# Synchronisation of the FFN weight-scale computation in a hand-scheduled gated cross-attention and ternary-FFN kernel

A Trainium2 kernel in raw Bass, reviewed for correctness before it was run.

## The reference

~~~python
import numpy as np
import jax
import jax.numpy as jnp
def _softmax(x, axis=-1):
    return jax.nn.softmax(x, axis=axis)
def _gelu(x):
    return jax.nn.gelu(x, approximate=True)
def _silu(x):
    return jax.nn.silu(x)
def _sigmoid(x):
    return jax.nn.sigmoid(x)
def _layernorm(x, axis=-1, eps=1e-05):
    m = jnp.mean(x, axis=axis, keepdims=True)
    v = jnp.var(x, axis=axis, keepdims=True)
    return (x - m) / jnp.sqrt(v + eps)
def _scatter_add(tgt, idx, src, axis=0):
    return tgt.at[idx].add(src)
def _segment_sum(src, seg, n):
    return jax.ops.segment_sum(src, seg, n)
kernel_name = 'mk_flamingo_gated_d1_seqx_r8_68a506'
def setup_inputs(seed: int=0):
    np.random.seed(seed)
    _w = jnp.asarray
    def _rec_inputs():
        import jax
        import jax.numpy as jnp
        _rk = jax.random.key(seed)
        x = -0.0002928 + 1 * jax.random.normal(jax.random.fold_in(_rk, 1), (8, 128, 256), jnp.float32)
        _lenS = 128 - jax.random.randint(jax.random.fold_in(_rk, 7), (8,), 0, max(1, 128 // 4) + 1, jnp.int32)
        _lenS2 = 128 - jax.random.randint(jax.random.fold_in(_rk, 8), (8,), 0, max(1, 128 // 4) + 1, jnp.int32)
        _ctx_2048P = jax.random.normal(jax.random.fold_in(_rk, 11), (8, 16, 256), jnp.float32)
        _ctx_2048c = jax.random.dirichlet(jax.random.fold_in(_rk, 511), 0.3 * jnp.ones((16,), jnp.float32), (8, 128))
        _ctx_2048t = jnp.einsum('bsk,bkd->bsd', _ctx_2048c, _ctx_2048P)
        _ctx_2048t = _ctx_2048t * jax.lax.rsqrt(jnp.mean(jnp.square(_ctx_2048t)) + 1e-12) * 0.953939
        ctx_2048 = -1.39393e-06 + 0.999914 * (_ctx_2048t + 0.3 * jax.random.normal(jax.random.fold_in(_rk, 611), (8, 128, 256), jnp.float32))
        _validS = jnp.arange(128)[None, :] < _lenS[:, None]
        _validS2 = jnp.arange(128)[None, :] < _lenS2[:, None]
        _causal = jnp.tril(jnp.ones((128, 128), dtype=bool))
        mask_Bx1x2048_fk1 = jnp.where(jnp.ones((8, 1, 256), dtype=bool), 1.0, 0.0).astype(jnp.float32)
        _g = jax.random.normal(jax.random.fold_in(_rk, 9001), (2, 1), jnp.float32)
        _g = jnp.sign(_g) * jnp.maximum(jnp.abs(_g), 1.0) + (_g == 0) * 1.0
        g_xattn = _g[0]
        g_ffn = _g[1]
        return (x, ctx_2048, mask_Bx1x2048_fk1, g_xattn, g_ffn)
    x, ctx_2048, mask_Bx1x2048_fk1, g_xattn, g_ffn = _rec_inputs()
    def _L0_xattn_setup():
        import math
        import jax, jax.numpy as jnp
        import numpy as np
        SIZE = 128
        HEADS = 16
        HEAD_DIM = SIZE // HEADS
        B, T, S = (2, 256, 256)
        NEG = 1000000.0
        key = jax.random.key(seed)
        ks = jax.random.split(key, 10)
        target = jax.random.normal(ks[0], (B, SIZE, T), dtype=jnp.float32)
        source = jax.random.normal(ks[1], (B, SIZE, S), dtype=jnp.float32)
        target_mask = (jax.random.uniform(ks[2], (B, 1, T)) > 0.1).astype(jnp.float32)
        source_mask = (jax.random.uniform(ks[3], (B, 1, S)) > 0.1).astype(jnp.float32)
        scale = 1.0 / math.sqrt(SIZE)
        Wq = jax.random.normal(ks[4], (SIZE, SIZE), dtype=jnp.float32) * scale
        Wk = jax.random.normal(ks[5], (SIZE, SIZE), dtype=jnp.float32) * scale
        Wv = jax.random.normal(ks[6], (SIZE, SIZE), dtype=jnp.float32) * scale
        bq = jax.random.normal(ks[7], (SIZE,), dtype=jnp.float32) * 0.01
        bk = jax.random.normal(ks[8], (SIZE,), dtype=jnp.float32) * 0.01
        bv = jax.random.normal(ks[9], (SIZE,), dtype=jnp.float32) * 0.01
        return {'target': target, 'source': source, 'target_mask': target_mask, 'source_mask': source_mask, 'Wq': Wq, 'bq': bq, 'Wk': Wk, 'bk': bk, 'Wv': Wv, 'bv': bv}
    _L0_xattn_all = _L0_xattn_setup()
    _L0_xattn_in = {k: v for k, v in _L0_xattn_all.items() if k in ('Wq', 'bq', 'Wk', 'bk', 'Wv', 'bv')}
    del _L0_xattn_all
    def _L0_ffn_setup():
        import jax, jax.numpy as jnp
        import numpy as np
        D_MODEL = 256
        D_FF = 1024
        def _act_quant(x):
            scale = 127.0 / jnp.clip(jnp.max(jnp.abs(x), axis=-1, keepdims=True), 1e-05)
            xq = jnp.clip(jnp.round(x * scale), -128.0, 127.0) / scale
            return x + jax.lax.stop_gradient(xq - x)
        def _weight_quant(w):
            scale = 1.0 / jnp.clip(jnp.mean(jnp.abs(w)), 1e-05)
            wq = jnp.clip(jnp.round(w * scale), -1.0, 1.0) / scale
            return w + jax.lax.stop_gradient(wq - w)
        def _bitlinear(x, w):
            return jnp.einsum('bsd,fd->bsf', _act_quant(x), _weight_quant(w))
        key = jax.random.key(seed)
        k_x, k_w1, k_w2 = jax.random.split(key, 3)
        x = jax.random.normal(k_x, (4, 512, D_MODEL), dtype=jnp.float32)
        W1 = jax.random.normal(k_w1, (D_FF, D_MODEL), dtype=jnp.float32) / np.sqrt(D_MODEL)
        W2 = jax.random.normal(k_w2, (D_MODEL, D_FF), dtype=jnp.float32) / np.sqrt(D_FF)
        return {'x': x, 'W1': W1, 'W2': W2}
    _L0_ffn_all = _L0_ffn_setup()
    _L0_ffn_in = {k: v for k, v in _L0_ffn_all.items() if k in ('W1', 'W2')}
    del _L0_ffn_all
    return {'x': x, 'ctx_2048': ctx_2048, 'mask_Bx1x2048_fk1': mask_Bx1x2048_fk1, 'g_xattn': g_xattn, 'g_ffn': g_ffn, 'L0_xattn_Wq': _L0_xattn_in['Wq'], 'L0_xattn_bq': _L0_xattn_in['bq'], 'L0_xattn_Wk': _L0_xattn_in['Wk'], 'L0_xattn_bk': _L0_xattn_in['bk'], 'L0_xattn_Wv': _L0_xattn_in['Wv'], 'L0_xattn_bv': _L0_xattn_in['bv'], 'L0_ffn_W1': _L0_ffn_in['W1'], 'L0_ffn_W2': _L0_ffn_in['W2']}
def reference(x, ctx_2048, mask_Bx1x2048_fk1, g_xattn, g_ffn, L0_xattn_Wq, L0_xattn_bq, L0_xattn_Wk, L0_xattn_bk, L0_xattn_Wv, L0_xattn_bv, L0_ffn_W1, L0_ffn_W2):
    import jax
    import jax.numpy as jnp
    def _L0_xattn_ref(target, source, target_mask, source_mask, Wq, bq, Wk, bk, Wv, bv):
        import math
        import jax, jax.numpy as jnp
        import numpy as np
        SIZE = 128
        HEADS = 16
        HEAD_DIM = SIZE // HEADS
        B, T, S = (2, 256, 256)
        NEG = 1000000.0
        b, _, t = target.shape
        s = source.shape[-1]
        q = jnp.einsum('oc,bct->bot', Wq, target) + bq[None, :, None]
        k = jnp.einsum('oc,bcs->bos', Wk, source) + bk[None, :, None]
        v = jnp.einsum('oc,bcs->bos', Wv, source) + bv[None, :, None]
        q = q.reshape(b, HEADS, HEAD_DIM, t)
        k = k.reshape(b, HEADS, HEAD_DIM, s)
        v = v.reshape(b, HEADS, HEAD_DIM, s)
        dot = jnp.einsum('bhdt,bhds->bhts', q, k) / math.sqrt(HEAD_DIM)
        mask = target_mask[:, :, :, None] * source_mask[:, :, None, :]
        dot = mask * dot - (1.0 - mask) * NEG
        amap = jax.nn.softmax(dot, axis=-1) * mask
        out = jnp.einsum('bhts,bhds->bhdt', amap, v)
        return out.reshape(b, HEADS * HEAD_DIM, t)
    def _L0_ffn_ref(x, W1, W2):
        import jax, jax.numpy as jnp
        import numpy as np
        D_MODEL = 256
        D_FF = 1024
        def _act_quant(x):
            scale = 127.0 / jnp.clip(jnp.max(jnp.abs(x), axis=-1, keepdims=True), 1e-05)
            xq = jnp.clip(jnp.round(x * scale), -128.0, 127.0) / scale
            return x + jax.lax.stop_gradient(xq - x)
        def _weight_quant(w):
            scale = 1.0 / jnp.clip(jnp.mean(jnp.abs(w)), 1e-05)
            wq = jnp.clip(jnp.round(w * scale), -1.0, 1.0) / scale
            return w + jax.lax.stop_gradient(wq - w)
        def _bitlinear(x, w):
            return jnp.einsum('bsd,fd->bsf', _act_quant(x), _weight_quant(w))
        h = jax.nn.silu(_bitlinear(x, W1))
        return _bitlinear(h, W2)
    x = x + jnp.tanh(g_xattn[0]) * _L0_xattn_ref(_layernorm(x, axis=-1), ctx_2048, mask_Bx1x2048_fk1, mask_Bx1x2048_fk1, L0_xattn_Wq, L0_xattn_bq, L0_xattn_Wk, L0_xattn_bk, L0_xattn_Wv, L0_xattn_bv)
    x = x + jnp.tanh(g_ffn[0]) * _L0_ffn_ref(_layernorm(x, axis=-1), L0_ffn_W1, L0_ffn_W2)
    return x
_drawn_inputs = setup_inputs
def setup_inputs(seed=0):
    import zlib
    import numpy as np
    out = dict(_drawn_inputs(seed))
    spreads = {}
    factors = {'L0_xattn_bq': 23.457, 'L0_xattn_bk': 64.0, 'L0_xattn_bv': 7.108}
    for name, (base, spread) in spreads.items():
        noise = np.random.default_rng([zlib.crc32(name.encode()), seed]).standard_normal(out[name].shape)
        drawn = base * np.exp(spread * noise) if base else spread * noise
        out[name] = jnp.asarray(drawn.astype(out[name].dtype))
    for name, factor in factors.items():
        out[name] = (out[name] * factor).astype(out[name].dtype)
    return out
~~~

## The kernel before

This version failed with a data race:

~~~text
PsumBankConflict: PSUM bank conflict (core 0): DVE READ(ps_pv) and the earlier PE WRITE(ps_pv) both use PSUM bank 6, partitions 0-31, and nothing orders them: the earlier instruction is PE instruction #14 and engine DVE is only synchronized with PE instructions through #13. Two engines may not access one 2048-byte PSUM bank within the same 32-partition quadrant at the same time, reads included and whether or not their bytes overlap (here partitions 0-127 on PE and 0-127 on DVE): the bank is one single-ported RAM per partition and the hardware does not arbitrate. On trn2 the NEFF runs to completion and NRT reports TRAINIUM_NC_ERROR_TYPE_PSUM_COLLISION (NRT_EXEC_COMPLETED_WITH_ERR, code 1004), a colliding read can return corrupted data and a colliding Activation or DVE write is mostly dropped; measured for every pairing of a PE write, an Activation read or write and a DVE read or write in one block, clean across quadrants and across banks. Order the two with a semaphore wait, or put them on different banks. (neuron-cc's scheduler fences such pairs, in a pass concourse does not run; Tile serializes the accesses to each PSUM bank.)
Prior Instruction I-1507 :  PE Matmult wait:S[w_sum]>=2 out=[dt.float32@ps_pv_set+1:[[512, 128], [1, 1]]] in=[dt.float32@wsum_set+1:[[2, 128], [1, 1]], dt.float32@ones_set:[[128, 128], [1, 128]]] start_tensor_calc=True stop_tensor_calc=True tile_size=(128, 128) tile_position=(0, 0)  update:S[w_tot]++1
[cut]
~~~

~~~python
from contextlib import ExitStack
import concourse.bass as bass
from concourse import mybir
F32 = mybir.dt.float32
BF16 = mybir.dt.bfloat16
F16 = mybir.dt.float16
ALU = mybir.AluOpType
ACT = mybir.ActivationFunctionType
AX_X = mybir.AxisListType.X
HD = 8
PARTS = 3
NEG = 1000000.0
EPS = 1e-5
ROUND = 1536.0
def gated_block(nc, x, ctx_in, mask, g_xattn, g_ffn, Wq, bq, Wk, bk, Wv, bv, W1, W2, out):
    B, C, T = x.shape
    H = C // HD
    FF = W1.shape[0]
    PAIRS = B // 2
    HP = H // 2
    SLOTS = B * HP
    QUADS = SLOTS // 2
    AHEAD = 13
    SPLIT_ROWS = PARTS * PARTS * HD
    MASK_ROW = SPLIT_ROWS
    SHIFT_ROW = 96
    K_MAX = SHIFT_ROW
    K_EXP = SHIFT_ROW + PARTS
    FC = FF // 128
    DC = T // 128
    RING = 4
    WN = float(FF * T)
    with ExitStack() as ctx:
        def sb(name, shape, dt):
            return ctx.enter_context(nc.sbuf_tensor(name, shape, dt))
        def psum(name, shape, dt):
            return ctx.enter_context(nc.psum_tensor(name, shape, dt))
        def sem(name):
            return ctx.enter_context(nc.semaphore(name))
        ps_exp = psum("ps_exp", [128, 2, 1024], F32)
        ps_max = psum("ps_max", [128, 2, 512], F32)
        ps_pv = psum("ps_pv", [128, 512], F32)
        ps_mix = psum("ps_mix", [128, 512], F32)
        x_sb = sb("x_sb", [128, B, T], F32)
        c_sb = sb("c_sb", [128, 2, 2 * T], F32)
        xn = sb("xn", [128, 2 * T], F32)
        mask_b = sb("mask_b", [128, B, T], F32)
        mask_s = sb("mask_s", [128, B, DC], F32)
        wqkv = sb("wqkv", [128, 3, 128], F32)
        wT = sb("wT", [128, 3, 128], F32)
        bias2 = sb("bias2", [128, 2], F32)
        bq_s = sb("bq_s", [128, 1], F32)
        bv_b = sb("bv_b", [128, 128], F32)
        gates = sb("gates", [128, 2], F32)
        tg = sb("tg", [128, 2], F32)
        ident = sb("ident", [128, 128], F32)
        ident16 = sb("ident16", [128, 128], F16)
        ones = sb("ones", [128, 128], F32)
        sel_o = sb("sel_o", [128, 32], F32)
        sel_s = sb("sel_s", [128, 32], F32)
        q_st = sb("q_st", [128, PAIRS, H, 2 * T], BF16)
        k_st = sb("k_st", [128, PAIRS, H, 2 * T], BF16)
        qk = sb("qk", [128, 2, 2 * T], F32)
        qk_p = sb("qk_p", [128, 2, PARTS, 2 * T], BF16)
        mrow = q_st[0:9, PAIRS - 1, H // 2:H, :].rearrange("r h t -> r (h t)").rearrange("r (o t) -> r o t", o=2)
        V_LEN = 2 * DC * H * 16
        v_aug = sb("v_aug", [128, 2, V_LEN + 16], F32)
        probs = sb("probs", [128, RING, 1024], F32)
        pv_sb = sb("pv_sb", [128, 4, T], F32)
        early = pv_sb[0:16, :, :].rearrange("p a b -> p (a b)")
        mflat = early[:, 0:256].rearrange("r (o s) -> r o s", o=2)
        mflat_p = early[:, 256:640].bitcast(BF16).rearrange("r (o i s) -> r o i s", o=2, i=PARTS)
        zero_t = early[:, 640:768].bitcast(BF16)
        one_t = early[:, 768:896].bitcast(BF16)
        stats = sb("stats", [128, 2, 6], F32)
        mv = sb("mv", [128, 2, 2], F32)
        rstd = sb("rstd", [128, 2], F32)
        minus_half = sb("minus_half", [128, 2], F32)
        mx = sb("mx", [128, 2, 2 * H], F32)
        negm = sb("negm", [H, T], F32)
        negm_p = sb("negm_p", [H, PARTS, T], BF16)
        rec = sb("rec", [128, T], F32)
        gain = sb("gain", [128, T], F32)
        att = rec
        w_nat = [k_st[:, 3, 8 * w:8 * w + 8, :].rearrange("p h t -> p (h t)").bitcast(F32) for w in range(2)]
        w_q = [q_st[:, 3, 4 * w:4 * w + 4, :].rearrange("p h t -> p (h t)").bitcast(F16) for w in range(2)]
        wsum = sb("wsum", [128, 2], F32)
        wmean = sb("wmean", [128, 2], F32)
        wscale = sb("wscale", [128, 2], F32)
        w1T = sb("w1T", [128, DC, FF], BF16)
        w2T = sb("w2T", [128, FC, T], BF16)
        h_big = [probs[:, 0:FF // 1024, :].rearrange("p a b -> p (a b)"), probs[:, 2:2 + FF // 1024, :].rearrange("p a b -> p (a b)")]
        hq = q_st[:, 0, 0:4, :].rearrange("p h t -> p (h t)").bitcast(F16).rearrange("p (i f) -> p i f", i=2)
        hT = q_st[:, 0, 4:8, :].rearrange("p h t -> p (h t)").rearrange("p (i f) -> p i f", i=2)
        y = gain
        yq = q_st[:, 0, FC, 0:T].bitcast(F16)
        yT = k_st[:, 0, 0:B, 0:T]
        sc = sb("sc", [128, B, 6], F32)
        mv2 = sb("mv2", [128, 2], F32)
        rstd2 = sb("rstd2", [128, 1], F32)
        hs = sb("hs", [128, 2, 4], F32)
        ps_turn = [ps_exp[:, 0, 0:512], ps_exp[:, 0, 512:1024], ps_exp[:, 1, 0:512], ps_exp[:, 1, 512:1024]]
        stats2 = sb("stats2", [128, 6], F32)
        names = """ld_x ld_x_rest ld_c0 ld_c1 ld_mask ld_mflat ld_wq ld_wk ld_wv ld_bias ld_gates ld_w1 ld_w2
            consts parts_split parts_out mrow_in pad_in pad_last
            wT_ready weights_T mask_turned mask_s_ready ln_stats rstd_ready xn_ready mix_ready
            qk_ready qk_hi qk_res qk_mid qk_lo v_raw v_ready tg_ready
            max_scores max_done shift_neg shift_hi shift_split shift_in exp_scores exp_done pv_done pv_copied
            att_ready x2_ready dve pool stored w_sum w_tot w_scaled w_rounded w_quant w_trans w_copied
            ln2_stats rstd2_ready y_deq yq_ready yT_ready h_psum h_ready hq_ready hT_psum hT_ready
            o_psum o_ready""".split()
        S = {n: sem(n) for n in names}
        ld_stack = [sem(f"stack_in{p}") for p in range(PAIRS)]
        ld_mask_rows = [sem(f"mask_rows_in{p}") for p in range(PAIRS)]
        STACK_DMAS = 2 * PARTS * PARTS
        FFN_AT = SLOTS + 3
        LAST = FFN_AT + B + 2
        PAIR_EVENTS = {"stats": -34, "xn": -33, "q": -32, "k": -30, "mid": -28, "v": 2 - AHEAD}
        ENTRY_EVENTS = {"shift": HP - AHEAD, "sel": HP + 2, "y_stats": HP + 4, "y_quant": HP + 6, "y_turn": HP + 7}
        def events(slot):
            use = [(w, p) for p in range(2, PAIRS) for w, at in PAIR_EVENTS.items() if slot == 2 * HP * p + at]
            return use + [(w, b) for b in range(B) for w, at in ENTRY_EVENTS.items() if slot == HP * b + at]
        MIX_USERS = ("q", "k", "v", "shift", "sel", "y_turn")
        mix_order = [(w, p) for p in range(2) for w in "qkv"]
        for s in range(-AHEAD, LAST):
            mix_order += [u for u in events(s) if u[0] in MIX_USERS]
        mix_at = {u: n for n, u in enumerate(mix_order)}
        mask_parts = nc.dram_tensor("mask_parts", (2 * PARTS, B * T), BF16, kind="Internal").ap()
        block = ctx.enter_context(nc.Block())
        def q_at(b, h):
            return q_st[:, b // 2, h, (b % 2) * T:(b % 2 + 1) * T]
        def k_at(b, h):
            return k_st[:, b // 2, h, (b % 2) * T:(b % 2 + 1) * T]
        def load_ctx(eng, p):
            eng.dma_start(c_sb[:, p % 2, :].rearrange("c (b t) -> c b t", b=2),
                          ctx_in[2 * p:2 * p + 2].rearrange("b c t -> c b t")).then_inc(S[f"ld_c{p % 2}"], 16)
        @block.sync
        def _(sp):
            sp.dma_start(x_sb[:, 0:2, :], x[0:2].rearrange("b c t -> c b t")).then_inc(S["ld_x"], 16)
            sp.dma_start(wqkv[:, 0, :], Wq).then_inc(S["ld_wq"], 16)
            sp.dma_start(mflat[:, 0, :], mask.rearrange("b o (c s) -> (b o c) s", s=128)).then_inc(S["ld_mflat"], 16)
            load_ctx(sp, 0)
            sp.dma_start(wqkv[:, 1, :], Wk).then_inc(S["ld_wk"], 16)
            sp.dma_start(mask_b[:, :, :].rearrange("p b t -> p (b t)"),
                         mask.rearrange("b o t -> o (b t)").to_broadcast([128, B * T])).then_inc(S["ld_mask"], 16)
            sp.dma_start(wqkv[:, 2, :], Wv).then_inc(S["ld_wv"], 16)
            sp.dma_start(x_sb[:, 2:B, :], x[2:B].rearrange("b c t -> c b t")).then_inc(S["ld_x_rest"], 16)
            load_ctx(sp, 1)
            def padding():
                n = (PAIRS - 1) * H * 2
                for st, lo, hi, tile in ((q_st, MASK_ROW + 9, SHIFT_ROW, zero_t), (k_st, MASK_ROW + 9, SHIFT_ROW, zero_t),
                                         (k_st, SHIFT_ROW, K_EXP, one_t)):
                    sp.dma_start(st[lo:hi, 0:PAIRS - 1, :, :].rearrange("r p h (b t) -> r (p h b) t", b=2),
                                 tile[0:hi - lo, :].unsqueeze(1).to_broadcast([hi - lo, n, T])).then_inc(S["pad_in"], 16)
            def last_padding():
                for st, lo, hi in ((q_st, MASK_ROW + 9, SHIFT_ROW), (k_st, MASK_ROW + 9, K_EXP)):
                    sp.dma_start(st[lo:hi, PAIRS - 1, :, :], st[lo:hi, 1, :, :]).then_inc(S["pad_last"], 16)
            def build_stack(p):
                for part, ready in enumerate(("qk_hi", "qk_mid", "qk_lo")):
                    sp.wait_ge(S[ready], p + 1)
                    for other in range(PARTS):
                        cq, ck = PARTS * part + other, PARTS * other + part
                        sp.dma_start(q_st[HD * cq:HD * (cq + 1), p, :, :], qk_p[:, 0, part, :]).then_inc(ld_stack[p], 16)
                        sp.dma_start(k_st[HD * ck:HD * (ck + 1), p, :, :], qk_p[:, 1, part, :]).then_inc(ld_stack[p], 16)
            def shift_rows(b):
                for part in range(PARTS):
                    if part == 0:
                        sp.wait_ge(S["shift_hi"], b + 1)
                    if part == 1:
                        sp.wait_ge(S["shift_split"], b + 1)
                    dst = q_st[SHIFT_ROW + part:SHIFT_ROW + part + 1, b // 2, :, (b % 2) * T:(b % 2 + 1) * T]
                    sp.dma_start(dst, negm_p[:, part, :]).then_inc(S["shift_in"], 16)
            sp.wait_ge(S["consts"], 7)
            padding()
            build_stack(0)
            build_stack(1)
            sp.wait_ge(S["mix_ready"], mix_at[("v", 1)] + 1)
            load_ctx(sp, 2)
            load_ctx(sp, 3)
            for s in range(-AHEAD, SLOTS):
                for what, n in events(s):
                    if what == "shift":
                        shift_rows(n)
                    if what == "q" and n == PAIRS - 1:
                        sp.wait_ge(S["w_copied"], 4)
                        sp.wait_ge(S["pad_in"], 48)
                        last_padding()
                    if what == "mid":
                        if n == PAIRS - 1:
                            sp.wait_ge(ld_mask_rows[n], 32)
                        build_stack(n)
            for b in range(B):
                sp.wait_ge(S["o_ready"], b + 1)
                sp.dma_start(out[b], x_sb[:, b, :]).then_inc(S["stored"], 16)
            sp.wait_ge(S["stored"], 16 * B)
        @block.gpsimd
        def _(pool):
            n = [0]
            def link(ins):
                n[0] += 1
                ins.then_inc(S["pool"], 1)
                pool.wait_ge(S["pool"], n[0])
            for eye in (ident, ident16):
                link(nc.gpsimd.memset(eye[:], 0.0))
                nc.gpsimd.affine_select(out=eye[:], in_=eye[:], compare_op=ALU.not_equal, fill=1.0, base=0,
                                        pattern=[[-1, 128]], channel_multiplier=1).then_inc(S["consts"], 1)
            link(nc.gpsimd.memset(minus_half[:], -0.5))
            nc.gpsimd.memset(zero_t[:], 0.0).then_inc(S["consts"], 1)
            nc.gpsimd.memset(one_t[:], 1.0).then_inc(S["consts"], 1)
            nc.gpsimd.memset(ones[:], 1.0).then_inc(S["consts"], 1)
            def inverse_std(var, r, minus, done):
                link(nc.gpsimd.tensor_scalar(r, var, EPS, None, ALU.add))
                nc.gpsimd.tensor_tensor(r, r, minus, ALU.pow).then_inc(done, 1)
            def pair_std(p):
                pool.wait_ge(S["ln_stats"], p + 1)
                inverse_std(mv[:, :, 1], rstd[:], minus_half[:], S["rstd_ready"])
            pair_std(0)
            for sel, base, step in ((sel_o, 0, -1), (sel_s, -HD, 0)):
                link(nc.gpsimd.memset(sel[:], 0.0))
                v = sel[:].rearrange("p (j d) -> p j d", j=4)
                nc.gpsimd.affine_select(out=v, in_=v, compare_op=ALU.not_equal, fill=1.0, base=base,
                                        pattern=[[-32, 4], [step, HD]], channel_multiplier=1).then_inc(S["consts"], 1)
            pool.wait_ge(S["ld_mflat"], 16)
            pool.wait_ge(S["mask_turned"], 1)
            link(nc.gpsimd.tensor_scalar(mflat[:, 1, :], mflat[:, 0, :], -NEG, NEG, ALU.mult, ALU.add))
            link(nc.gpsimd.tensor_scalar(mflat[:, 0, :], mflat[:, 0, :], -1.0, None, ALU.mult))
            link(nc.gpsimd.tensor_copy(mflat_p[:, :, 0, :], mflat[:]))
            link(nc.gpsimd.tensor_tensor(mflat[:], mflat[:], mflat_p[:, :, 0, :], ALU.subtract))
            link(nc.gpsimd.tensor_copy(mflat_p[:, :, 1, :], mflat[:]))
            nc.gpsimd.tensor_tensor(mflat_p[:, :, 2, :], mflat[:], mflat_p[:, :, 1, :], ALU.subtract).then_inc(S["parts_split"], 1)
            pool.wait_ge(S["parts_split"], 1)
            pool.dma_start(mask_parts.rearrange("n (r s) -> r n s", s=128),
                           mflat_p[:].rearrange("r o i s -> r (o i) s")).then_inc(S["parts_out"], 16)
            pool.wait_ge(S["parts_out"], 16)
            for i in range(PARTS):
                pool.dma_start(mrow[PARTS * i:PARTS * (i + 1), 0, :],
                               mask_parts[i:i + 1, :].to_broadcast([PARTS, B * T])).then_inc(S["mrow_in"], 16)
                pool.dma_start(mrow[PARTS * i:PARTS * (i + 1), 1, :],
                               mask_parts[PARTS:2 * PARTS, :]).then_inc(S["mrow_in"], 16)
            pool.wait_ge(S["mrow_in"], 16 * 2 * PARTS)
            def mask_rows(p):
                for o, st in ((0, q_st), (1, k_st)):
                    src = mrow[:, o, p * 2 * T:(p + 1) * 2 * T].unsqueeze(1)
                    pool.dma_start(st[MASK_ROW:MASK_ROW + 9, p, :, :],
                                   src.to_broadcast([9, H, 2 * T])).then_inc(ld_mask_rows[p], 16)
            mask_rows(0)
            pair_std(1)
            def low_parts(p):
                pool.wait_ge(S["qk_mid"], p + 1)
                nc.gpsimd.tensor_tensor(qk_p[:, :, 2, :], qk[:], qk_p[:, :, 1, :], ALU.subtract).then_inc(S["qk_lo"], 1)
            def residue(p):
                pool.wait_ge(S["qk_hi"], p + 1)
                nc.gpsimd.tensor_tensor(qk[:], qk[:], qk_p[:, :, 0, :], ALU.subtract).then_inc(S["qk_res"], 1)
            def mask_v(p):
                pool.wait_ge(S["v_raw"], p + 1)
                if p == 0:
                    pool.wait_ge(S["mask_s_ready"], 1)
                v = v_aug[:, p % 2, 0:V_LEN].rearrange("s (i n) -> s i n", i=2 * DC)
                v = v.rearrange("s i (h d) -> s i h d", h=H)
                m = mask_s[:, 2 * p:2 * p + 2, :].rearrange("s b c -> s (b c)").unsqueeze(2).unsqueeze(3)
                v = v[:, :, :, 0:HD]
                nc.gpsimd.tensor_tensor(v, v, m.to_broadcast([128, 2 * DC, H, HD]), ALU.mult).then_inc(S["v_ready"], 1)
            mask_v(0)
            residue(1)
            low_parts(1)
            mask_v(1)
            mask_rows(1)
            mask_rows(2)
            def shift_low(b):
                pool.wait_ge(S["shift_hi"], b + 1)
                link(nc.gpsimd.tensor_tensor(negm[:], negm[:], negm_p[:, 0, :], ALU.subtract))
                link(nc.gpsimd.tensor_copy(negm_p[:, 1, :], negm[:]))
                nc.gpsimd.tensor_tensor(negm_p[:, 2, :], negm[:], negm_p[:, 1, :], ALU.subtract).then_inc(S["shift_split"], 1)
            for s in range(-AHEAD, LAST):
                for what, i in events(s):
                    if what == "stats":
                        pair_std(i)
                    if what == "k":
                        residue(i)
                    if what == "mid":
                        low_parts(i)
                    if what == "stats" and i == PAIRS - 1:
                        pool.wait_ge(S["w_copied"], 4)
                        mask_rows(i)
                    if what == "v":
                        mask_v(i)
                    if what == "shift":
                        shift_low(i)
                    if what == "sel":
                        pool.wait_ge(S["att_ready"], i + 1)
                        nc.gpsimd.tensor_tensor(x_sb[:, i, :], x_sb[:, i, :], att[:], ALU.add).then_inc(S["x2_ready"], 1)
                    if what == "y_stats":
                        pool.wait_ge(S["ln2_stats"], i + 1)
                        inverse_std(mv2[:, 1:2], rstd2[:], minus_half[:, 0:1], S["rstd2_ready"])
        @block.scalar
        def _(act):
            with nc.allow_non_contiguous_dma(reason="128 biases, once"):
                for o, bvec in ((0, bq), (1, bk)):
                    act.dma_start(bias2[:, o:o + 1], bvec.rearrange("(h d o) -> d h o", d=HD, o=1)).then_inc(S["ld_bias"], 16)
            act.dma_start(bv_b[:], bv.rearrange("(o c) -> o c", o=1).to_broadcast([128, 128])).then_inc(S["ld_bias"], 16)
            for o, g in ((0, g_xattn), (1, g_ffn)):
                act.dma_start(gates[:, o:o + 1], g.rearrange("(o c) -> o c", o=1).to_broadcast([128, 1])).then_inc(S["ld_gates"], 16)
            act.dma_start(w_nat[0].rearrange("p (c d) -> p c d", c=FC),
                          W1.rearrange("(c p) d -> p c d", p=128)).then_inc(S["ld_w1"], 16)
            act.dma_start(w_nat[1].rearrange("p (a f) -> p a f", a=DC),
                          W2.rearrange("(a p) f -> p a f", p=128)).then_inc(S["ld_w2"], 16)
            act.wait_ge(S["ld_gates"], 32)
            nc.scalar.activation(tg[:], gates[:], ACT.Tanh).then_inc(S["tg_ready"], 1)
            def high_parts(p):
                act.wait_ge(S["qk_ready"], 2 * p + 2)
                if p >= 1:
                    act.wait_ge(ld_stack[p - 1], 16 * STACK_DMAS)
                nc.scalar.activation(qk_p[:, :, 0, :], qk[:], ACT.Copy).then_inc(S["qk_hi"], 1)
            def middle_parts(p):
                act.wait_ge(S["qk_res"], p + 1)
                nc.scalar.activation(qk_p[:, :, 1, :], qk[:], ACT.Copy).then_inc(S["qk_mid"], 1)
            high_parts(0)
            middle_parts(0)
            for w in range(2):
                act.wait_ge(S["ld_w2"] if w else S["ld_w1"], 16)
                if w:
                    act.wait_ge(S["w_sum"], 1)
                nc.scalar.activation(ps_exp[:].rearrange("p a b -> p (a b)"), w_nat[w], ACT.Abs,
                                     accum_out=wsum[:, w:w + 1]).then_inc(S["w_sum"], 1)
            for w in range(2):
                act.wait_ge(S["w_scaled"], w + 1)
                nc.scalar.activation(w_q[w], w_nat[w], ACT.Copy, bias=ROUND,
                                     scale=wscale[:, w:w + 1]).then_inc(S["w_rounded"], 1)
            high_parts(1)
            middle_parts(1)
            for w in range(2):
                act.wait_ge(S["w_trans"], w + 1)
                for half in range(2):
                    src = ps_exp[:, w, half * 512:(half + 1) * 512].bitcast(F16)
                    if w == 0:
                        dst = w1T[:, :, :].rearrange("d k (c p) -> d c k p", c=FC)[:, 4 * half:4 * half + 4]
                        src = src.rearrange("d (c k p) -> d c k p", c=4, k=DC)
                    else:
                        dst = w2T[:, 4 * half:4 * half + 4, :]
                        src = src.rearrange("f (c d) -> f c d", c=4)
                    nc.scalar.activation(dst, src, ACT.Copy, bias=-ROUND).then_inc(S["w_copied"], 1)
            def silu(b):
                act.wait_ge(S["h_psum"], b + 1)
                if b == 0:
                    act.wait_ge(S["y_deq"], B)
                if b >= 2:
                    act.wait_ge(S["hq_ready"], b - 1)
                nc.scalar.activation(h_big[b % 2], ps_exp[:, b % 2, :], ACT.Silu,
                                     scale=sc[:, b, 3:4]).then_inc(S["h_ready"], 1)
            def h_turned(b):
                act.wait_ge(S["hT_psum"], b + 1)
                if b >= 2:
                    act.wait_ge(S["o_psum"], b - 1)
                nc.scalar.activation(hT[:, b % 2, :], ps_max[:, b % 2, :].bitcast(F16), ACT.Copy,
                                     bias=-ROUND).then_inc(S["hT_ready"], 1)
            for s in range(-AHEAD, LAST):
                if 0 <= s < SLOTS:
                    act.wait_ge(S["exp_scores"], s + 1)
                    if s >= RING:
                        act.wait_ge(S["pv_done"], (s - RING) // 2 + 1)
                    nc.scalar.activation(probs[:, s % RING, :], ps_exp[:, s % 2, :], ACT.Exp).then_inc(S["exp_done"], 1)
                if s % 2 and 3 <= s < SLOTS + 2:
                    q = (s - 3) // 2
                    act.wait_ge(S["pv_done"], q + 1)
                    if q >= 4 and q % 4 == 0:
                        act.wait_ge(S["mix_ready"], mix_at[("sel", q // 4 - 1)] + 1)
                    nc.scalar.activation(pv_sb[:, q % 4, :], ps_pv[:, 0:T], ACT.Copy).then_inc(S["pv_copied"], 1)
                for what, i in events(s):
                    if what == "k":
                        high_parts(i)
                    if what == "mid":
                        middle_parts(i)
                    if what == "y_turn":
                        act.wait_ge(S["mix_ready"], mix_at[("y_turn", i)] + 1)
                        nc.scalar.activation(yT[:, i, :], ps_mix[:, 0:T // 2].bitcast(F16), ACT.Copy,
                                             bias=-ROUND).then_inc(S["yT_ready"], 1)
                t = s - FFN_AT
                if 0 <= t < B:
                    silu(t)
                if 1 <= t < B + 1:
                    h_turned(t - 1)
        @block.vector
        def _(dve):
            n = [0]
            def link(ins):
                n[0] += 1
                ins.then_inc(S["dve"], 1)
                dve.wait_ge(S["dve"], n[0])
            def pair_stats(p):
                dve.wait_ge(S["ld_x_rest"] if p else S["ld_x"], 16)
                for i in range(2):
                    link(nc.vector.bn_stats(stats[:, i, :], x_sb[:, 2 * p + i, :]))
                link(nc.vector.bn_aggr(mv[:, 0, :], stats[:, 0, :]))
                nc.vector.bn_aggr(mv[:, 1, :], stats[:, 1, :]).then_inc(S["ln_stats"], 1)
            def pair_normalise(p):
                dve.wait_ge(S["rstd_ready"], p + 1)
                if p:
                    dve.wait_ge(S["mix_ready"], mix_at[("q", p - 1)] + 1)
                for i in range(2):
                    nc.vector.tensor_scalar(xn[:, i * T:(i + 1) * T], x_sb[:, 2 * p + i, :], mv[:, i, 0:1],
                                            rstd[:, i:i + 1], ALU.subtract, ALU.mult).then_inc(S["xn_ready"], 1)
            def evac_qk(what, p):
                o = "qk".index(what)
                dve.wait_ge(S["mix_ready"], mix_at[(what, p)] + 1)
                if o == 0 and p == 0:
                    dve.wait_ge(S["ld_mask"], 16)
                if o == 0 and p >= 1:
                    dve.wait_ge(S["qk_lo"], p)
                b = bq_s[:] if o == 0 else bias2[:, 1:2]
                nc.vector.scalar_tensor_tensor(out=qk[:, o, :], in0=ps_mix[:], scalar=b,
                                               in1=mask_b[:, 2 * p:2 * p + 2, :].rearrange("p b t -> p (b t)"),
                                               op0=ALU.add, op1=ALU.mult).then_inc(S["qk_ready"], 1)
            def evac_v(p):
                dve.wait_ge(S["mix_ready"], mix_at[("v", p)] + 1)
                if p >= 2:
                    dve.wait_ge(S["pv_done"], H // 4 * 2 * (p - 1))
                out_v = v_aug[:, p % 2, 0:V_LEN].rearrange("s (i h d) -> s i h d", i=2 * DC, h=H)[:, :, :, 0:HD]
                in_v = ps_mix[:].rearrange("s (i h d) -> s i h d", i=2 * DC, h=H)
                bias = bv_b[:].rearrange("s (i h d) -> s i h d", i=1, h=H).to_broadcast([128, 2 * DC, H, HD])
                nc.vector.tensor_tensor(out_v, in_v, bias, ALU.add).then_inc(S["v_raw"], 1)
            pair_stats(0)
            dve.wait_ge(S["ld_bias"], 48)
            link(nc.vector.tensor_scalar(bq_s[:], bias2[:, 0:1], HD ** -0.5, None, ALU.mult))
            for o in range(3):
                dve.wait_ge(S["wT_ready"], o + 1)
                src = ps_turn[o][:, 0:128]
                dst = wT[:, o, :]
                if o < 2:
                    src = src.rearrange("c (h d) -> c d h", d=HD)
                    dst = dst.rearrange("c (d h) -> c d h", d=HD)
                nc.vector.tensor_scalar(dst, src, HD ** -0.5 if o == 0 else 1.0, None, ALU.mult).then_inc(S["weights_T"], 1)
                if o == 0:
                    pair_normalise(0)
            dve.wait_ge(S["mask_turned"], 1)
            nc.vector.tensor_copy(mask_s[:].rearrange("s b c -> s (b c)"), ps_turn[3][:, 0:B * DC]).then_inc(S["mask_s_ready"], 1)
            evac_qk("q", 0)
            evac_qk("k", 0)
            pair_stats(1)
            dve.wait_ge(S["qk_hi"], 1)
            nc.vector.tensor_tensor(qk[:], qk[:], qk_p[:, :, 0, :], ALU.subtract).then_inc(S["qk_res"], 1)
            for i in range(2):
                link(nc.vector.memset(v_aug[:, i], 0.0))
            dve.wait_ge(S["qk_mid"], 1)
            nc.vector.tensor_tensor(qk_p[:, :, 2, :], qk[:], qk_p[:, :, 1, :], ALU.subtract).then_inc(S["qk_lo"], 1)
            for i in range(2):
                link(nc.vector.memset(v_aug[:, i, 0:V_LEN].rearrange("s (n d) -> s n d", d=16)[:, :, HD:HD + 1], 1.0))
            evac_v(0)
            pair_normalise(1)
            evac_qk("q", 1)
            evac_qk("k", 1)
            for w in range(2):
                dve.wait_ge(S["w_tot"], w + 1)
                link(nc.vector.tensor_scalar(wmean[:, w:w + 1], ps_pv[:, w:w + 1], 1.0 / WN, 1e-5, ALU.mult, ALU.max))
                nc.vector.reciprocal(wscale[:, w:w + 1], wmean[:, w:w + 1]).then_inc(S["w_scaled"], 1)
            evac_v(1)
            for w in range(2):
                dve.wait_ge(S["w_rounded"], w + 1)
                nc.vector.tensor_scalar(w_q[w], w_q[w], ROUND - 1.0, ROUND + 1.0, ALU.max, ALU.min).then_inc(S["w_quant"], 1)
            def row_max(g, hh):
                b, h = g // HP, 2 * (g % HP) + hh
                dve.wait_ge(S["max_scores"], 2 * g + hh + 1)
                if h == 0 and b >= 2:
                    dve.wait_ge(S["mix_ready"], mix_at[("shift", b - 2)] + 1)
                nc.vector.tensor_reduce(mx[:, b % 2, :].rearrange("t (c h) -> t h c", c=2)[:, h, :],
                                        ps_max[:, hh, :].rearrange("t (c s) -> t c s", c=2), AX_X,
                                        ALU.max).then_inc(S["max_done"], 1)
            def shift_high(b):
                dve.wait_ge(S["mix_ready"], mix_at[("shift", b)] + 1)
                if b >= 1:
                    dve.wait_ge(S["shift_in"], 16 * PARTS * b)
                link(nc.vector.tensor_scalar(negm[:], ps_mix[0:H, 0:T], -1.0, None, ALU.mult))
                nc.vector.tensor_copy(negm_p[:, 0, :], negm[:]).then_inc(S["shift_hi"], 1)
            def attention_out(b):
                dve.wait_ge(S["mix_ready"], mix_at[("sel", b)] + 1)
                if b == 0:
                    dve.wait_ge(S["tg_ready"], 1)
                if b >= 1:
                    dve.wait_ge(S["x2_ready"], b)
                link(nc.vector.reciprocal(rec[:], ps_mix[:, T:2 * T]))
                link(nc.vector.scalar_tensor_tensor(out=gain[:], in0=rec[:], scalar=tg[:, 0:1], in1=mask_b[:, b, :],
                                                    op0=ALU.mult, op1=ALU.mult))
                nc.vector.tensor_tensor(att[:], ps_mix[:, 0:T], gain[:], ALU.mult).then_inc(S["att_ready"], 1)
            def y_stats(b):
                dve.wait_ge(S["x2_ready"], b + 1)
                link(nc.vector.bn_stats(stats2[:], x_sb[:, b, :]))
                nc.vector.bn_aggr(mv2[:], stats2[:]).then_inc(S["ln2_stats"], 1)
            def quant_scale(v, at):
                link(nc.vector.tensor_reduce(at[0], v, AX_X, ALU.max, apply_absolute_value=True))
                link(nc.vector.tensor_scalar(at[1], at[0], 1e-5, 1.0 / 127.0, ALU.max, ALU.mult))
                link(nc.vector.reciprocal(at[2], at[1]))
            def y_quant(b):
                at = [sc[:, b, i:i + 1] for i in range(4)]
                dve.wait_ge(S["rstd2_ready"], b + 1)
                link(nc.vector.tensor_scalar(y[:], x_sb[:, b, :], mv2[:, 0:1], rstd2[:], ALU.subtract, ALU.mult))
                quant_scale(y[:], at)
                nc.vector.tensor_scalar(at[3], at[1], wmean[:, 0:1], None, ALU.mult).then_inc(S["y_deq"], 1)
                if b >= 1:
                    dve.wait_ge(S["mix_ready"], mix_at[("y_turn", b - 1)] + 1)
                nc.vector.tensor_scalar(yq[:], y[:], at[2], ROUND, ALU.mult, ALU.add).then_inc(S["yq_ready"], 1)
            def h_quant(b):
                i = b % 2
                at = [hs[:, i, j:j + 1] for j in range(4)]
                dve.wait_ge(S["h_ready"], b + 1)
                quant_scale(h_big[i], at)
                if b >= 2:
                    dve.wait_ge(S["hT_psum"], b - 1)
                nc.vector.tensor_scalar(hq[:, i], h_big[i], at[2], ROUND, ALU.mult, ALU.add).then_inc(S["hq_ready"], 1)
                link(nc.vector.tensor_scalar(at[3], at[1], wmean[:, 1:2], tg[:, 1:2], ALU.mult, ALU.mult))
            def add_ffn(b):
                dve.wait_ge(S["o_psum"], b + 1)
                nc.vector.scalar_tensor_tensor(out=x_sb[:, b, :], in0=ps_pv[:, 0:T], scalar=hs[:, b % 2, 3:4],
                                               in1=x_sb[:, b, :], op0=ALU.mult, op1=ALU.add).then_inc(S["o_ready"], 1)
            for s in range(-AHEAD, LAST):
                if s + AHEAD < SLOTS:
                    row_max(s + AHEAD, 0)
                    row_max(s + AHEAD, 1)
                for what, i in events(s):
                    if what == "stats":
                        pair_stats(i)
                    if what == "xn":
                        pair_normalise(i)
                    if what in "qk":
                        evac_qk(what, i)
                    if what == "v":
                        evac_v(i)
                    if what == "shift":
                        shift_high(i)
                    if what == "sel":
                        attention_out(i)
                    if what == "y_stats":
                        y_stats(i)
                    if what == "y_quant":
                        y_quant(i)
                t = s - FFN_AT
                if 2 <= t < B + 2:
                    add_ffn(t - 2)
                if 0 <= t < B:
                    h_quant(t)
        @block.tensor
        def _(pe):
            pe.wait_ge(S["consts"], 5)
            for o, name in enumerate(("ld_wq", "ld_wk", "ld_wv")):
                pe.wait_ge(S[name], 16)
                nc.tensor.transpose(ps_turn[o][:, 0:128], wqkv[:, o, :], ident[:]).then_inc(S["wT_ready"], 1)
                if o == 0:
                    pe.wait_ge(S["ld_mflat"], 16)
                    nc.tensor.transpose(ps_turn[3][:, 0:B * DC], mflat[:, 0, :], ident[0:16, 0:16]).then_inc(S["mask_turned"], 1)
            def take_mix(u):
                if mix_at[u]:
                    what, i = mix_order[mix_at[u] - 1]
                    reader, count = {"q": ("qk_ready", 2 * i + 1), "k": ("qk_ready", 2 * i + 2), "v": ("v_raw", i + 1),
                                     "shift": ("shift_hi", i + 1), "sel": ("att_ready", i + 1),
                                     "y_turn": ("yT_ready", i + 1)}[what]
                    pe.wait_ge(S[reader], count)
            def into_mix(what, i):
                take_mix((what, i))
                if what == "q":
                    pe.wait_ge(S["weights_T"], 1)
                    pe.wait_ge(S["xn_ready"], 2 * i + 2)
                    ins = nc.tensor.matmul(ps_mix[:], wT[:, 0, :], xn[:], start=True, stop=True)
                elif what == "k":
                    pe.wait_ge(S["weights_T"], 2)
                    pe.wait_ge(S[f"ld_c{i % 2}"], 16 * (i // 2 + 1))
                    ins = nc.tensor.matmul(ps_mix[:], wT[:, 1, :], c_sb[:, i % 2, :], start=True, stop=True)
                elif what == "v":
                    pe.wait_ge(S["weights_T"], 3)
                    for j in range(2 * DC):
                        ins = nc.tensor.matmul(ps_mix[:, j * 128:(j + 1) * 128], c_sb[:, i % 2, j * 128:(j + 1) * 128],
                                               wT[:, 2, :], start=True, stop=True)
                elif what == "shift":
                    pe.wait_ge(S["max_done"], H * (i + 1))
                    for c in range(2):
                        ins = nc.tensor.transpose(ps_mix[0:H, c * 128:(c + 1) * 128],
                                                  mx[:, i % 2, c * H:(c + 1) * H], ident[:])
                elif what == "sel":
                    pe.wait_ge(S["consts"], 7)
                    pe.wait_ge(S["pv_copied"], 4 * (i + 1))
                    for o, sel in ((0, sel_o), (1, sel_s)):
                        for g in range(4):
                            ins = nc.tensor.matmul(ps_mix[32 * g:32 * g + 32, o * T:(o + 1) * T], sel[:],
                                                   pv_sb[:, g, :], start=True, stop=True)
                else:
                    pe.wait_ge(S["yq_ready"], i + 1)
                    for k in range(DC):
                        ins = nc.tensor.transpose(ps_mix[:, 64 * k:64 * (k + 1)].bitcast(F16),
                                                  yq[:, k * 128:(k + 1) * 128], ident16[:])
                ins.then_inc(S["mix_ready"], 1)
            into_mix("q", 0)
            into_mix("k", 0)
            into_mix("v", 0)
            into_mix("q", 1)
            into_mix("k", 1)
            pe.wait_ge(S["weights_T"], 3)
            for w in range(2):
                pe.wait_ge(S["w_sum"], w + 1)
                nc.tensor.matmul(ps_pv[:, w:w + 1], ones[:], wsum[:, w:w + 1], start=True, stop=True).then_inc(S["w_tot"], 1)
            into_mix("v", 1)
            def turn_weights(w):
                pe.wait_ge(S["w_quant"], w + 1)
                for half in range(2):
                    dst = ps_exp[:, w, half * 512:(half + 1) * 512].bitcast(F16)
                    for j in range(8):
                        c, a = 4 * half + j // 2, j % 2
                        src = w_q[0][:, c * T + a * 128:c * T + (a + 1) * 128] if w == 0 else \
                            w_q[1][:, a * FF + c * 128:a * FF + (c + 1) * 128]
                        ins = nc.tensor.transpose(dst[:, j * 128:(j + 1) * 128], src, ident16[:])
                ins.then_inc(S["w_trans"], 1)
            def max_scores(g, hh):
                b = g // HP
                if g % (2 * HP) == 0 and hh == 0:
                    pe.wait_ge(ld_stack[b // 2], 16 * STACK_DMAS)
                    pe.wait_ge(ld_mask_rows[b // 2], 32)
                    if b == 0:
                        pe.wait_ge(S["pad_in"], 48)
                        pe.wait_ge(S["mask_s_ready"], 1)
                    if b // 2 == PAIRS - 1:
                        pe.wait_ge(S["pad_last"], 32)
                h = 2 * (g % HP) + hh
                if g >= 1:
                    pe.wait_ge(S["max_done"], 2 * g + hh - 1)
                for c in range(2):
                    ins = nc.tensor.matmul(ps_max[:, hh, c * T:(c + 1) * T], q_at(b, h)[0:K_MAX, c * 128:(c + 1) * 128],
                                           k_at(b, h)[0:K_MAX, :], start=True, stop=True)
                ins.then_inc(S["max_scores"], 1)
            def exp_scores(g):
                b = g // HP
                if g % HP == 0:
                    pe.wait_ge(S["shift_in"], 16 * PARTS * (b + 1))
                if g == 0:
                    pe.wait_ge(S["w_copied"], 4)
                if g >= 2:
                    pe.wait_ge(S["exp_done"], g - 1)
                for hh in range(2):
                    h = 2 * (g % HP) + hh
                    for c in range(2):
                        o = hh * 512 + c * T
                        ins = nc.tensor.matmul(ps_exp[:, g % 2, o:o + T], k_at(b, h)[0:K_EXP, c * 128:(c + 1) * 128],
                                               q_at(b, h)[0:K_EXP, :], start=True, stop=True)
                ins.then_inc(S["exp_scores"], 1)
            def attend(q, c):
                b = q // 4
                if c == 0:
                    pe.wait_ge(S["exp_done"], 2 * q + 2)
                    pe.wait_ge(S["v_ready"], b // 2 + 1)
                    if q:
                        pe.wait_ge(S["pv_copied"], q)
                for j in range(4):
                    h = 4 * (q % 4) + j
                    g = 2 * q + j // 2
                    o = (j % 2) * 512 + c * T
                    v0 = ((b % 2 * DC + c) * H + h) * 16
                    ins = nc.tensor.matmul(ps_pv[32 * j:32 * j + 32, 0:T], v_aug[:, b // 2 % 2, v0:v0 + 32],
                                           probs[:, g % RING, o:o + T], start=(c == 0), stop=(c == 1))
                if c == 1:
                    ins.then_inc(S["pv_done"], 1)
            def up(b):
                pe.wait_ge(S["yT_ready"], b + 1)
                if b >= 2:
                    pe.wait_ge(S["h_ready"], b - 1)
                for o in range(0, FF, 512):
                    for k in range(DC):
                        ins = nc.tensor.matmul(ps_exp[:, b % 2, o:o + 512], yT[:, b, k * 128:(k + 1) * 128],
                                               w1T[:, k, o:o + 512], start=(k == 0), stop=(k == DC - 1))
                ins.then_inc(S["h_psum"], 1)
            def turn_h(b):
                pe.wait_ge(S["hq_ready"], b + 1)
                if b >= 2:
                    pe.wait_ge(S["hT_ready"], b - 1)
                for c in range(FC):
                    ins = nc.tensor.transpose(ps_max[:, b % 2, 64 * c:64 * (c + 1)].bitcast(F16),
                                              hq[:, b % 2, c * 128:(c + 1) * 128], ident16[:])
                ins.then_inc(S["hT_psum"], 1)
            def down(b):
                pe.wait_ge(S["hT_ready"], b + 1)
                if b >= 1:
                    pe.wait_ge(S["o_ready"], b)
                for c in range(FC):
                    ins = nc.tensor.matmul(ps_pv[:, 0:T], hT[:, b % 2, c * 128:(c + 1) * 128], w2T[:, c, :],
                                           start=(c == 0), stop=(c == FC - 1))
                ins.then_inc(S["o_psum"], 1)
            for s in range(-AHEAD, LAST):
                if 0 <= s < SLOTS:
                    exp_scores(s)
                if s + AHEAD < SLOTS:
                    max_scores(s + AHEAD, 0)
                if 2 <= s < SLOTS + 2:
                    attend(s // 2 - 1, s % 2)
                if s + AHEAD < SLOTS:
                    max_scores(s + AHEAD, 1)
                if s in (-AHEAD + 3, -AHEAD + 6):
                    turn_weights((s + AHEAD) // 3 - 1)
                for what, i in events(s):
                    if what in MIX_USERS:
                        into_mix(what, i)
                t = s - FFN_AT
                if 0 <= t < B:
                    up(t)
                if 1 <= t < B + 1:
                    turn_h(t - 1)
                if 2 <= t < B + 2:
                    down(t - 2)
_INS = ["x", "ctx_2048", "mask_Bx1x2048_fk1", "g_xattn", "g_ffn", "L0_xattn_Wq", "L0_xattn_bq", "L0_xattn_Wk",
        "L0_xattn_bk", "L0_xattn_Wv", "L0_xattn_bv", "L0_ffn_W1", "L0_ffn_W2"]
def kernel(**inputs):
    import numpy as np
    import concourse.bacc as bacc
    from concourse.bass_utils import run_bass_kernel_spmd
    nc = bacc.Bacc("TRN2", target_bir_lowering=False, num_devices=1)
    arrays, args = {}, []
    for name in _INS:
        a = np.ascontiguousarray(inputs[name])
        arrays[f"in_{name}"] = a
        args.append(nc.dram_tensor(f"in_{name}", a.shape, mybir.dt.from_np(a.dtype), kind="ExternalInput").ap())
    args.append(nc.dram_tensor("out_0", arrays["in_x"].shape, F32, kind="ExternalOutput").ap())
    gated_block(nc, *args)
    r = run_bass_kernel_spmd(nc, [arrays], core_ids=[0])
    return r.results[0]["out_0"]
~~~

## The change

The kernel computes gated cross-attention followed by a quantised FFN, with every engine ordered by explicit semaphores in a slot-based software pipeline. Both weight totals are formed by ones-matmuls into two columns of the `ps_pv` bank, and VectorE turns them into mean and scale. The edit makes VectorE wait for both totals before it reads either column, so that PE and VectorE are never in that PSUM bank together. The rest of the pipeline is kept as it was.

~~~diff
--- before.py
+++ after.py
@@ -447,10 +447,10 @@
             evac_v(0)
             pair_normalise(1)
             evac_qk("q", 1)
             evac_qk("k", 1)
+            dve.wait_ge(S["w_tot"], 2)
             for w in range(2):
-                dve.wait_ge(S["w_tot"], w + 1)
                 link(nc.vector.tensor_scalar(wmean[:, w:w + 1], ps_pv[:, w:w + 1], 1.0 / WN, 1e-5, ALU.mult, ALU.max))
                 nc.vector.reciprocal(wscale[:, w:w + 1], wmean[:, w:w + 1]).then_inc(S["w_scaled"], 1)
             evac_v(1)
             for w in range(2):
~~~

## The check

The check is the build for the chip, then a run in the instruction-level simulator with its race detector on. The run must end, and the outputs must be finite and agree with the reference within bounds. The ways it can end:

A. it passes
B. a data race: two accesses to the same memory (SBUF, PSUM or DRAM) that nothing orders, a PSUM bank conflict among them
C. a semaphore race: a wait that different increments can meet, or an increment or clear that is not ordered with a wait and can change what the wait sees
D. deadlock or hang: instructions wait on each other for ever, whether the build finds the cycle, the simulator stops, or the run times out
E. NaN or inf turns up in an output or on the way
F. wrong values: finite, but they differ from the reference by more than the check allows
G. a read of memory that was never written or still holds another tile's data, or an access out of bounds
H. the build refuses the kernel: no space, an operand or instruction that the hardware rules do not allow, or a check of the builder such as low-precision accumulation
I. the chip stops the program with an error

## The review, before the run

Sizes: B=8, T=256, H=16, HP=8, SLOTS=64, AHEAD=13, FFN_AT=67, LAST=77.

**The edited place.** PE writes `ps_pv[:, 0:1]` and `ps_pv[:, 1:2]`, one `w_tot` increment each. VectorE now waits `w_tot` >= 2 before both reads, so the reported conflict is gone.
- No cycle arises here. `w_tot`=2 needs `w_sum`=2, and ScalarE's two Abs passes never wait on `w_scaled`.
- The second matmul's `start=True` clears the bank's written-bits but not column 0's data. `evac_v` already depends on the same behaviour.
- The next PE write to `ps_pv` is `attend(0, 0)`. It waits `exp_done`, which ScalarE raises only after it has waited `w_scaled` >= 2.

**Later code the earlier failure may have hidden, checked and found safe.**
- `ps_exp`: `turn_weights` follows `w_quant`; `exp_scores(0)` waits `w_copied` >= 4; later trips wait `exp_done` >= g-1.
- `ps_max`: the wait `max_done >= 2 * g + hh - 1` matches `row_max(g-1, hh)`.
- `ps_mix`: both the PE order and `mix_at` come from `events`, and `take_mix` waits for the previous reader.
- `probs`, `pv_sb` and `v_aug` reuse: the `pv_done` and `sel` counts work out.
- `mrow` lies under `build_stack(3)`. SP waits `ld_mask_rows[3]`. The `mask_rows(2)` read is covered through `shift_hi` >= 4 at slot 19, because PE waits `ld_mask_rows[2]` for g=32 earlier in that slot.
- `w_nat` and `w_q` lie under pair 3. SP and Pool both wait `w_copied` >= 4 before overwriting them.
- `yq` and `yT` lie over batch 0's stacks, whose last PE read is at slot 7. The first overwrites, at slots 14 and 15, follow `sel(0)` on PE.
- `qk_res` and `qk_lo` are incremented by VectorE for p=0 and by Pool afterwards. The chain through `ld_stack[0]` and `qk_hi` orders them.
- DMA counts: 288 per stack, 48 per shift, 48 and 32 for padding, 32 per mask pair. All match their waits.
- Uninitialised reads: the stack, mask, pad and shift rows together fill rows 0 to 98. `v_aug` is cleared including its 16-element tail.
- Numerics: adding 1536 in fp16 rounds to integers, and the three-way bf16 split covers all nine products.

**The attention-to-FFN handover deserves the least trust.** `silu(0)` runs on ScalarE at s=67 and has `if b == 0: act.wait_ge(S["y_deq"], B)`, so it needs `y_deq` >= 8.

`y_deq` rises once per `y_quant(b)`, which VectorE runs at slot `HP * b + HP + 6`, that is 8b+14. `y_quant(6)` is at slot 62 and `y_quant(7)` at slot 70. When VectorE reaches slot 67, `y_deq` is 7.

At slot 67 VectorE has t=0 and enters `h_quant(0)`, whose first act is `dve.wait_ge(S["h_ready"], b + 1)`. Only `silu` increments `h_ready`.

VectorE therefore waits at slot 67 for ScalarE, and ScalarE waits for an instruction VectorE issues at slot 70. Even `y_stats(7)`, at slot 68, lies behind the blocked wait.

No other engine can break the cycle:
- PE finishes `up(0)` and raises `h_psum` without needing either party. It then stops in `turn_h(0)` on `hq_ready`.
- Pool stops on `ln2_stats` >= 8.
- SP stops on `o_ready` >= 1.

Everything up to slot 66 can run: `sel(7)` at slot 66 needs `pv_copied` >= 32, which ScalarE reaches at slot 65. The stall therefore comes after the whole attention phase. The change touches neither `FFN_AT`, the `y_deq` wait nor the `y_quant` slot.

Chances: A 3%, B 4%, C 1%, D 89%, E 0.5%, F 1%, G 0.5%, H 0.5%, I 0.5%.

Forecast: D.

## The result

The version deadlocked.

~~~text
DeadlockException: Deadlock detected!
simulate(): machine quiescent with 31 timeline(s) still parked — deadlock:
  core 0 I-1353: parked on SemWait { wait: SyncWait { sync_type: semaphore, id: 163, ant_name: Some("h_ready"), wait_mode: sem_ge_imm, wait_value: Some(1), wait_reg: None }, receive_overhead_ns: 7 }
  core 0 I-1355: parked on DeviceAcquire { device: Engine { engine: DVE, component: WAIT_STAGE }, role: OTHER, parts: DeviceParts { mask: 65535, mode: 0 } }
  core 0 I-1357: parked on DeviceAcquire { device: Engine { engine: DVE, component: WAIT_STAGE }, role: OTHER, parts: DeviceParts { mask: 65535, mode: 0 } }
  core 0 I-1359: parked on DeviceAcquire { device: Engine { engine: DVE, component: WAIT_STAGE }, role: OTHER, parts: DeviceParts { mask: 65535, mode: 0 } }
  core 0 I-1360: parked on DeviceAcquire { device: Engine { engine: DVE, component: WAIT_STAGE }, role: OTHER, parts: DeviceParts { mask: 65535, mode: 0 } }
  core 0 I-1362: parked on DeviceAcquire { device: Engine { engine: DVE, component: WAIT_STAGE }, role: OTHER, parts: DeviceParts { mask: 65535, mode: 0 } }
  core 0 I-198: parked on SemWait { wait: SyncWait { sync_type: semaphore, id: 168, ant_name: Some("o_ready"), wait_mode: sem_ge_imm, wait_value: Some(1), wait_reg: None }, receive_overhead_ns: 0 }
  core 0 I-2805: parked on DeviceAcquire { device: Engine { engine: PE, component: WAIT_STAGE }, role: OTHER, parts: DeviceParts { mask: 65535, mode: 0 } }
  core 0 I-2805: parked on SemWait { wait: SyncWait { sync_type: semaphore, id: 164, ant_name: Some("hq_ready"), wait_mode: sem_ge_imm, wait_value: Some(1), wait_reg: None }, receive_overhead_ns: 29 }
  core 0 I-2806: parked on DeviceAcquire { device: Engine { engine: PE, component: WAIT_STAGE }, role: OTHER, parts: DeviceParts { mask: 65535, mode: 0 } }
  core 0 I-2807: parked on DeviceAcquire { device: Engine { engine: PE, component: WAIT_STAGE }, role: OTHER, parts: DeviceParts { mask: 65535, mode: 0 } }
  core 0 I-2808: parked on DeviceAcquire { device: Engine { engine: PE, component: WAIT_STAGE }, role: OTHER, parts: DeviceParts { mask: 65535, mode: 0 } }
  core 0 I-2809: parked on DeviceAcquire { device: Engine { engine: PE, component: WAIT_STAGE }, role: OTHER, parts: DeviceParts { mask: 65535, mode: 0 } }
  core 0 I-2810: parked on DeviceAcquire { device: Engine { engine: PE, component: WAIT_STAGE }, role: OTHER, parts: DeviceParts { mask: 65535, mode: 0 } }
  core 0 I-2811: parked on DeviceAcquire { device: Engine { engine: PE, component: WAIT_STAGE }, role: OTHER, parts: DeviceParts { mask: 65535, mode: 0 } }
[cut]
~~~

## The repair

A later version passed the same check. Against the failing version:

~~~diff
--- before.py
+++ after.py
@@ -341,8 +341,7 @@
                     nc.scalar.activation(dst, src, ACT.Copy, bias=-ROUND).then_inc(S["w_copied"], 1)
             def silu(b):
                 act.wait_ge(S["h_psum"], b + 1)
-                if b == 0:
-                    act.wait_ge(S["y_deq"], B)
+                act.wait_ge(S["y_deq"], b + 1)
                 if b >= 2:
                     act.wait_ge(S["hq_ready"], b - 1)
                 nc.scalar.activation(h_big[b % 2], ps_exp[:, b % 2, :], ACT.Silu,
~~~

## Why

**The fault.** Two lines together close a cycle. In `silu`, ScalarE runs `if b == 0:` and then `act.wait_ge(S["y_deq"], B)`, with B = 8. In `h_quant`, VectorE's first act is `dve.wait_ge(S["h_ready"], b + 1)`.

**Slots.** HP = 8 and SLOTS = 64, so `FFN_AT = SLOTS + 3` is 67. `y_deq` is raised only in `y_quant(b)`. VectorE runs that at slot HP·b + HP + 6 = 8b + 14, which gives 14, 22, …, 62 for b = 0..6 and 70 for b = 7.

**Code order on VectorE.** `y_quant(6)` is at slot 62, `h_quant(0)` at slot 67, `y_stats(7)` at slot 68 and `y_quant(7)` at slot 70. On ScalarE, `silu(0)` is at slot 67, and `silu` is the only code that raises `h_ready`.

**Order of events.**
- Both engines reach slot 67 with `y_deq` at 7.
- ScalarE waits in `silu(0)` for an eighth increment. That belongs to `y_quant(7)`, three slots further on in VectorE's stream.
- VectorE waits in `h_quant(0)` for `h_ready` >= 1, which only that held `silu(0)` can give.

**The tool's message.** I-1353 parked on `h_ready` with value 1 is VectorE in `h_quant(0)`; the entries behind it are parked on the DVE wait stage. I-2805 on `hq_ready` >= 1, among entries on the PE wait stage, is `turn_h(0)`, since `hq_ready` comes after the held wait in `h_quant(0)`. I-198 on `o_ready` >= 1 is SP's first output store. PE and SP are only victims.

**The repair.** It replaces the first-batch wait with `act.wait_ge(S["y_deq"], b + 1)` in every `silu(b)`. This matches the data need. `silu(b)` reads `scale=sc[:, b, 3:4]`, and the instruction that writes that column in `y_quant(b)` is the one that raises `y_deq` for the (b+1)-th time.

For b = 0..6 the count is met by slot 62. `silu(7)` needs 8 and stands at slot 74. To reach slot 70 VectorE needs `h_ready` up to 3, `x2_ready` at 8, `hT_psum` at 1 and `o_psum` at 1. These come from `silu(0)` to `silu(2)`, Pool's `sel` step for batch 7, `turn_h(0)` and `down(0)`, none of which needs `y_quant(7)`. The cycle is gone.

It is a cure and not a silencing. The read of the scale stays guarded for each batch, and the later version passed the same check.

The old wait was not needed to protect `probs`, which `h_big` reuses. PE's last `attend` is at slot 65, before `up(0)` at slot 67, and `silu` still waits on `h_psum`.

**Unrelated lines.** The reviewed edit, `dve.wait_ge(S["w_tot"], 2)`, did not cause this. The `y_deq` wait and `FFN_AT` stood unchanged in the version before. That version stopped first at the PSUM conflict on `ps_pv`. With that conflict removed, the run went on as far as the FFN.

**Not settled.** The listing prints 15 of 31 parked timelines, and neither ScalarE's wait on `y_deq` nor Pool's wait is among them. That half rests on the code and on the repair touching only this wait. Raising `FFN_AT` to 70 would also place `y_quant(7)` ahead of `h_quant(0)`; not run.

## On a chip

The chip would hang as well: ScalarE and VectorE each run their own in-order stream, and neither count can ever be reached. The Trainium skill's page "Debugging Trainium Hangs" names an unsatisfiable set of semaphore waits as a cause of hangs, which end in an execution timeout. No run on a chip is shown.

## The review in hindsight

The review was right, both in the letter and in the cause. The deciding step was turning the event table into slots: "`y_quant(6)` is at slot 62 and `y_quant(7)` at slot 70", set against `h_quant(0)` at slot 67. That showed the eighth `y_deq` increment lying behind a wait that only `silu(0)` could satisfy.

It also closed the edited place first. It showed that waiting for both totals adds no cycle, then went on to code that the earlier failure had kept from running. Its predictions for PE (`hq_ready`) and SP (`o_ready` >= 1) match the printed listing.

One small inaccuracy: it has PE go from `up(0)` to the stop in `turn_h(0)`. PE also runs `up(1)` at slot 68 before that; its inputs are ready, so the result is unchanged.

## What to carry to other kernels

When a fix removes the first failure of a hand-synchronised kernel, review the phases that the failure kept from running, since a deadlock can sit there untouched by the edit. For every wait that asks for a whole batch of increments, compute the slot of the last increment on the producing engine, and check that nothing earlier in that engine's stream waits on the code behind the wait. Where one compute engine raises the count in item order, and the full wait guards no buffer reuse besides, prefer a wait for exactly the item being read, such as `b + 1`, over a wait for all of them at the first trip. A partial count on a semaphore shared by DMAs in flight does not say which data has landed.
